# A change to a kernel

A Trainium2 kernel in raw Bass. Each change is traced through the code before it is run; then its result is given, and at the end why.

## The inputs

From the reference program:

~~~python
kernel_name = 'mk_gnn_resnorm_d2_gnn_r32_7be6f5'
~~~

The reference program's inputs, by name, type and shape:

~~~text
x: float32 [50000, 128]
src: int32 [50000]
dst: int32 [50000]
edge_attr_128: float32 [50000, 128]
L0_gnn_Wm1: float32 [256, 256]
L0_gnn_bm1: float32 [256]
L0_gnn_Wm2: float32 [256, 128]
L0_gnn_bm2: float32 [128]
L0_gnn_Wn: float32 [256, 128]
L0_gnn_bn: float32 [128]
L1_gnn_WQ: float32 [128, 128]
L1_gnn_WK: float32 [128, 128]
L1_gnn_WV: float32 [128, 128]
L1_gnn_WE: float32 [128, 128]
L1_gnn_gamma1: float32 [128]
L1_gnn_beta1: float32 [128]
L1_gnn_gamma2: float32 [128]
L1_gnn_beta2: float32 [128]
L1_gnn_W1: float32 [128, 256]
L1_gnn_b1: float32 [256]
L1_gnn_W2: float32 [256, 128]
L1_gnn_b2: float32 [128]
~~~

## The kernel

This version passes the check below. Parts that the changes do not touch are left out, as marked.

~~~python
from contextlib import ExitStack
import concourse.bass as bass
from concourse import mybir
F32 = mybir.dt.float32
I32 = mybir.dt.int32
ALU = mybir.AluOpType
ACT = mybir.ActivationFunctionType
AX = mybir.AxisListType
P = 128
D = 128
ROWS = 8
BLOCK = P * ROWS
HALF = BLOCK // 2
TILES = 4
GROUP = P * TILES
SPANS = (1, 2, 2, 3)
FIRST = (0, 1, 3, 5)
# ... lines 18 to 23 left out
HEADS = 8
DH = D // HEADS
AT = D + HEADS
LN_EPS = 1e-5
# ... lines 28 to 33 stand in the diff
    return table[bass.ds(base, SPANS[j] * P), :].rearrange("(p c) f -> p (c f)", c=SPANS[j])
def chunks_of(j):
    return slice(FIRST[j], FIRST[j] + SPANS[j])
def parts_of(n):
    whole = n - n % 16
    return [(a, b) for a, b in ((0, whole), (whole, n)) if b > a]
def loop(eng, first, end):
    if end > first:
        yield first
    if end > first + 1:
        with eng.Fori(first + 1, end) as i:
            yield i
def gate(g, eng):
    eng.sem_inc(g.gates[eng.engine], 1)
class Graph:
    def __init__(self, nc, ctx, args):
# ... lines 50 to 74 left out
        self.E = self.src.shape[0]
        self.BLOCKS = -(-self.N // BLOCK)
        self.GROUPS = -(-self.E // GROUP)
        self.NP = self.BLOCKS * BLOCK
# ... lines 79 to 88 stand in the diff
        def dram(name, shape, dt=F32):
            return nc.dram_tensor(name, shape, dt)
        self.gates = {eng.engine: ctx.enter_context(nc.semaphore(f"gate{n}"))
                      for n, eng in enumerate((nc.gpsimd, nc.sync, nc.vector))}
        self.sums = [dram(f"sums{t}", (self.NP + GROUP, D)) for t in range(2)]
        self.attn_sums = dram("attn_sums", (self.NP + GROUP, AT))
        self.x1_table = dram("x1_table", (self.NP, D))
        self.turned_table = dram("turned_table", (self.BLOCKS * P, BLOCK))
        self.offset_table = dram("offset_table", (self.EP,))
        self.base_table = dram("base_table", (self.GROUPS * TILES,), I32)
        def sb(name, shape, dt=F32):
            return ctx.enter_context(nc.sbuf_tensor(name, shape, dt))
        self.ident = sb("ident", [P, P])
# ... lines 102 to 121 left out
        self.windowed = sb("windowed", [1, 1], I32)
        self.window_row = sb("window_row", [P, CHUNKS])
        self.window_col = sb("window_col", [P, CHUNKS, P])
# ... lines 125 to 130 stand in the diff
    with ExitStack() as ctx:
        def sb(name, shape, dt=F32):
            return ctx.enter_context(nc.sbuf_tensor(name, shape, dt))
# ... lines 134 to 158 left out
        ps_offsets = ctx.enter_context(nc.psum_tensor("ps_offsets", [P, TILES, P], F32))
        ps_misses = ctx.enter_context(nc.psum_tensor("ps_misses", [P, 1], F32))
        ps_edges = ctx.enter_context(nc.psum_tensor("ps_edges", [P, 2, TILES, P], F32))
        ps_turn = ctx.enter_context(nc.psum_tensor("ps_turn", [P, 512], F32))
        ps_fold = ctx.enter_context(nc.psum_tensor("ps_fold", [P, 512], F32))
# ... lines 164 to 184 left out
        block = ctx.enter_context(nc.Block())
# ... lines 186 to 209 left out
        def _(sp):
            sp.wait_ge(filled, 2)
            for k, ends in enumerate((g.src, g.dst)):
                sp.dma_start(edge_rows[0:G, k, 0:3 * P].rearrange("g (j q) -> g j q", q=P),
                             ends[0:3 * g.QUARTER].rearrange("(j g q) -> g j q", j=3, q=P)
# ... lines 215 to 246 left out
        def _(act):
            for to, of in loads:
                act.dma_start(to, of, allow_slow_non_contiguous=True).then_inc(weights_loaded, 16)
# ... lines 250 to 253 left out
            act.copy(Wm2_turned[:, :], ps_turn[:, 0:2 * D]).then_inc(fold_inputs, 1)
# ... lines 255 to 281 left out
        def _(dve):
# ... lines 283 to 309 left out
            for j in range(TILES):
                ends = dve.tensor_scalar(window_ends[0:G, j:j + 1], base_rows[0:G, j:j + 1], float(SPANS[j] * P),
                                         None, ALU.add)
            ends.then_inc(misses_ready, 1)
# ... lines 314 to 337 left out
def start_sums(g):
    nc = g.nc
    with ExitStack() as ctx:
        def sb(name, shape, dt=F32):
            return ctx.enter_context(nc.sbuf_tensor(name, shape, dt))
# ... lines 343 to 346 left out
        x_in = [sb(f"x_in{b}", [P, BLOCK]) for b in range(2)]
        turned = [sb(f"turned{h}", [P, HALF]) for h in range(2)]
        new_sums = [sb(f"new_sums{b}", [P, BLOCK]) for b in range(2)]
# ... lines 350 to 352 left out
        ps_turn = [ctx.enter_context(nc.psum_tensor(f"ps_turn_a{h}", [P, 512], F32)) for h in range(2)]
        ps_sum = [ctx.enter_context(nc.psum_tensor(f"ps_sum_a{h}", [P, 512], F32)) for h in range(2)]
        x_loaded = [sem(f"x_loaded{b}") for b in range(2)]
        x_turned = [[sem(f"x_turned{b}{h}") for h in range(2)] for b in range(2)]
# ... lines 357 to 360 left out
        earlier_ready = sem("earlier_ready")
        spare_ready = sem("spare_ready")
        pieces = parts_of(g.TAIL_PARTS)
# ... lines 364 to 393 stand in the diff
                    pe.wait_ge(bias_added[h], n)
                    for r in range(4):
# ... lines 396 to 405 stand in the diff
                n = i * 2 + b
                for h in range(2):
                    act.wait_ge(x_turned[b][h], i + 1)
                    act.copy(turned[h][:, :], ps_turn[h][:, :]).then_inc(x_copied[h], 1)
            for i in loop(act, 0, g.BLOCKS // 2):
                body(i, 0)
                body(i, 1)
            body(g.BLOCKS // 2, 0)
        @block.vector
        def _(dve):
            def body(i, b):
                n = i * 2 + b
                for h in range(2):
                    dve.wait_ge(projected[h], n + 1)
                    dve.wait_ge(sums_stored[b], i * 16)
                    dve.tensor_tensor(
                        new_sums[b][:, h * HALF:(h + 1) * HALF].rearrange("p (r c) -> p r c", c=D),
                        ps_sum[h][:, :].rearrange("p (r c) -> p r c", c=D),
                        g.bn_all[:, :].unsqueeze(1).broadcast_to([P, 4, D]), ALU.add).then_inc(bias_added[h], 1)
            for i in loop(dve, 0, g.BLOCKS // 2):
                body(i, 0)
                body(i, 1)
            body(g.BLOCKS // 2, 0)
# ... lines 429 to 434 left out
        def _(pool):
# ... lines 436 to 441 left out
            def store(i, b):
                n = i * 2 + b
                for h in range(2):
                    pool.wait_ge(bias_added[h], n + 1)
                gate(g, pool)
                pool.dma_start(rows_of(g.sums[0], n * BLOCK), new_sums[b][:, :]).then_inc(sums_stored[b], 16)
            for i in loop(pool, 0, g.BLOCKS // 2):
                store(i, 0)
                store(i, 1)
            store(g.BLOCKS // 2, 0)
            for b in range(2):
                pool.wait_ge(sums_stored[b], 16 * ((g.BLOCKS + 1 - b) // 2))
    nc.clear_and_free_semaphores(sems)
    nc.all_engine_barrier()
def update_nodes(g, s, k):
    nc = g.nc
    n0 = k * g.BLOCKS
    slot0 = [k * ((g.BLOCKS + 1 - b) // 2) for b in range(2)]
    with ExitStack() as ctx:
        def sb(name, shape):
            return ctx.enter_context(nc.sbuf_tensor(f"{name}_u{k}", shape, F32))
        sums_in = [sb(f"sums_in{b}", [P, BLOCK]) for b in range(2)]
        turned = [sb(f"turned{h}", [P, HALF]) for h in range(2)]
        new_sums = [sb(f"new_sums{b}", [P, BLOCK]) for b in range(2)]
        ps_turn = [ctx.enter_context(nc.psum_tensor(f"ps_turn_u{k}{h}", [P, 512], F32)) for h in range(2)]
        ps_sum = [ctx.enter_context(nc.psum_tensor(f"ps_sum_u{k}{h}", [P, 512], F32)) for h in range(2)]
        block = ctx.enter_context(nc.Block())
        def over_blocks(eng, body):
            for i in loop(eng, 0, g.BLOCKS // 2):
                body(i * 2, i, 0)
                body(i * 2 + 1, i, 1)
            body(g.BLOCKS - 1, g.BLOCKS // 2, 0)
        @block.sync
        def _(sp):
            def load(n, i, b):
                sp.wait_ge(s["h_turned"][b][1], i + slot0[b])
                gate(g, sp)
                sp.dma_start(sums_in[b][:, :], rows_of(g.sums[k % 2], n * BLOCK)).then_inc(s["sums_loaded"][b], 16)
            over_blocks(sp, load)
        @block.scalar
        def _(act):
            def body(n, i, b):
                for h in range(2):
                    act.wait_ge(s["h_turned"][b][h], i + slot0[b] + 1)
                    act.activation(turned[h][:, :], ps_turn[h][:, :], ACT.Relu).then_inc(s["h_copied"][h], 1)
            over_blocks(act, body)
        @block.tensor
        def _(pe):
            def body(n, i, b):
                pe.wait_ge(s["sums_loaded"][b], (i + slot0[b]) * 16 + 16)
                for h in range(2):
                    pe.wait_ge(s["h_copied"][h], n + n0)
                    for r in range(4):
                        at = (4 * h + r) * D
                        mm = pe.transpose(ps_turn[h][:, r * P:(r + 1) * P], sums_in[b][:, at:at + D], g.ident[:, :])
                    mm.then_inc(s["h_turned"][b][h], 1)
                for h in range(2):
                    pe.wait_ge(s["h_copied"][h], n + n0 + 1)
                    pe.wait_ge(s["sum_ready"][h], n + n0)
                    for r in range(4):
                        mm = pe.matmul(ps_sum[h][:, r * D:(r + 1) * D], turned[h][:, r * P:(r + 1) * P],
                                       g.Wna_sb[:, :], start=True, stop=True)
                    mm.then_inc(s["h_projected"][h], 1)
# ... lines 505 to 507 left out
            def body(n, i, b):
                for h in range(2):
                    dve.wait_ge(s["h_projected"][h], n + n0 + 1)
                    dve.wait_ge(s["sums_stored"][b], (i + slot0[b]) * 16)
                    dve.tensor_tensor(
                        new_sums[b][:, h * HALF:(h + 1) * HALF].rearrange("p (r c) -> p r c", c=D),
                        ps_sum[h][:, :].rearrange("p (r c) -> p r c", c=D),
                        g.bn_all[:, :].unsqueeze(1).broadcast_to([P, 4, D]), ALU.add).then_inc(s["sum_ready"][h], 1)
            over_blocks(dve, body)
        @block.gpsimd
        def _(pool):
            def store(n, i, b):
                for h in range(2):
                    pool.wait_ge(s["sum_ready"][h], n + n0 + 1)
                gate(g, pool)
                pool.dma_start(rows_of(g.sums[(k + 1) % 2], n * BLOCK), new_sums[b][:, :]).then_inc(s["sums_stored"][b], 16)
# ... lines 524 to 549 left out
def wait_for_scatters(s, eng, b, groups):
    for j in range(TILES):
        eng.wait_ge(s["scattered"][b][j], 16 * groups)
# ... lines 553 to 624 left out
def find_target_rows(g, s, dve, runs, i, b, offsets, target_row):
    dve.wait_ge(s["offsets_loaded"][b], (i + runs) * 16 + 16)
    dve.wait_ge(s["target_rows_picked"][b], i + runs)
    for streams in ALIKE:
# ... lines 629 to 631 left out
        span, at, n = SPANS[some[0]], FIRST[some[0]], len(some)
# ... lines 633 to 641 left out
        last = dve.tensor_scalar(spread[b][:, chunks_of(j), :].rearrange("p c q -> p (c q)"),
                                 g.window_col[:, chunks_of(j), :].rearrange("p c q -> p (c q)"),
                                 g.offset_col[:, bass.ds(i * 2 + b, 1), j:j + 1].rearrange("p a t -> p (a t)"),
                                 None, ALU.is_equal)
# ... lines 646 to 651 left out
        last = dve.scalar_tensor_tensor(out=matches[:, j, :], in0=same[b][:, j, :], scalar=1.0,
                                        in1=g.earlier[:, :], op0=ALU.mult, op1=ALU.mult,
                                        accum_out=repeats[:, j:j + 1])
# ... lines 655 to 663 left out
def pass_messages(g, s, k, table, zeros=None):
# ... lines 665 to 667 left out
    with ExitStack() as ctx:
        def sb(name, shape, dt=F32):
            return ctx.enter_context(nc.sbuf_tensor(f"{name}_m{k}", shape, dt))
        def ps(name):
            return ctx.enter_context(nc.psum_tensor(f"{name}_m{k}", [P, 512], F32))
# ... lines 673 to 681 left out
        ps_turn = [ps(f"ps_turn{e}") for e in range(2)]
# ... lines 683 to 693 left out
        def place_of(j):
            u = 0 if j in halves[0] else 1
            at = 0 if j == halves[u][0] else SPANS[halves[u][0]]
# ... lines 697 to 699 left out
        def _(pool):
# ... lines 701 to 706 left out
            def window_result_of(b, j):
                u, at = place_of(j)
# ... lines 709 to 739 left out
        def _(pe):
# ... lines 741 to 788 left out
            def pick_targets(i, b, tiles):
# ... lines 790 to 793 left out
                for j in tiles:
                    to = ps_turn[1][:, j * P:(j + 1) * P]
# ... lines 796 to 803 left out
            def sum_windows(i, b):
# ... lines 805 to 808 left out
                for j in halves[0] + halves[1]:
                    u, at = place_of(j)
# ... lines 811 to 834 left out
        def _(act):
# ... lines 836 to 862 left out
            def general(act):
                for i in loop(act, 0, PAIRS):
# ... lines 865 to 870 left out
            def windowed(act):
# ... lines 872 to 883 left out
                for i in loop(act, 0, PAIRS - 1):
# ... lines 885 to 892 left out
        def _(dve):
# ... lines 894 to 897 left out
            def copy_targets():
                if k:
                    copy = dve.tensor_scalar(turned[1][:, :], ps_turn[1][:, :], 0.0, None, ALU.max)
                else:
                    copy = dve.tensor_copy(turned[1][:, :], ps_turn[1][:, :])
# ... lines 903 to 911 left out
            def general(dve):
                for i in loop(dve, 0, PAIRS):
# ... lines 914 to 920 left out
            def windowed(dve):
# ... lines 922 to 936 left out
                for i in loop(dve, 0, PAIRS - 1):
# ... lines 938 to 941 left out
            in_its_form(g, dve, general, windowed)
def over_blocks(g, eng, body):
    for i in loop(eng, 0, g.BLOCKS // 2):
# ... lines 945 to 959 stand in the diff
    last.then_inc(s["row_stats"], 1)
    dve.wait_ge(s["row_stats"], n + 1)
    gate(g, dve)
    for r in range(ROWS):
        last = dve.bn_aggr(moments[:, r, :], stats[:, r, :])
    last.then_inc(s["row_moments"], 1)
def finish_messages(g, s):
    nc = g.nc
    with ExitStack() as ctx:
        def sb(name, shape):
            return ctx.enter_context(nc.sbuf_tensor(f"{name}_f", shape, F32))
        sums_in = [sb(f"sums_in{b}", [P, BLOCK]) for b in range(2)]
        x_in = [sb(f"x_in{b}", [P, BLOCK]) for b in range(2)]
        total = [sb(f"total{b}", [P, BLOCK]) for b in range(2)]
# ... lines 974 to 977 left out
        minus_mean = sb("minus_mean", [P, ROWS, 1])
        x1 = [sb(f"x1{b}", [P, BLOCK]) for b in range(2)]
        pieces = parts_of(g.TAIL_PARTS)
# ... lines 981 to 1001 stand in the diff
                row_statistics(g, dve, s, total[b], stats, row_moments, n)
                dve.wait_ge(s["rooted"], n + 1)
                dve.reciprocal(inverse[:, :, :], root[:, :, :]).then_inc(s["inverted"], 1)
                dve.wait_ge(s["inverted"], n + 1)
# ... lines 1006 to 1034 stand in the diff
    return i + (b + by) // 2, (b + by) % 2
def attend(g, s):
    nc = g.nc
    PAIRS = g.GROUPS // 2
    with ExitStack() as ctx:
        def sb(name, shape, dt=F32):
            return ctx.enter_context(nc.sbuf_tensor(f"{name}_t", shape, dt))
        def ps(name, n=512):
            return ctx.enter_context(nc.psum_tensor(f"{name}_t", [P, n], F32))
# ... lines 1044 to 1067 left out
        def place_of(j):
            r = [j in streams for streams in rounds].index(True)
            at = sum(SPANS[k] for k in rounds[r] if k < j)
            return r, at
        ps_turn = ps("ps_turn")
# ... lines 1073 to 1077 left out
        block = ctx.enter_context(nc.Block())
        @block.gpsimd
        def _(pool):
            def end(b, j, e):
                at = e * TILES + j
                return gathered[b][e][:, j, :], g.x1_table[:, :], numbers[b][:, at:at + 1]
            def result_of(b, j):
                return g.attn_sums[:, :], targets_to[b][:, j:j + 1], result[b][:, j, :]
            def window_result_of(b, j):
                r, at = place_of(j)
                at += round_at[r]
                return g.attn_sums, window_sums[b][:, at:at + SPANS[j], :].rearrange("p c f -> p (c f)")
            in_its_form(
                g, pool,
                lambda eng: gather_and_scatter(g, s, eng, 0, lambda b, j: [end(b, j, 0), end(b, j, 1)],
                                               result_of, PAIRS),
                lambda eng: gather_and_add_windows(
                    g, s, eng, 0, lambda b, j: [end(b, j, e) for e in range(1 + (j in FETCHED))],
                    window_result_of, PAIRS))
        @block.sync
        def _(sp):
            def load_edges(i, b, last=False):
                n = i * 2 + b
                sp.wait_ge(s["edges_turned"][b], i)
                gate(g, sp)
                sp.dma_start(edges_in[b][:, 0:3, :],
                             g.edge_attr_128[0:3 * g.QUARTER, :].rearrange("(j e) c -> e j c", j=3)
                             [bass.ds(n * P, P), :, :]).then_inc(s["edges_loaded"][b], 16)
# ... lines 1106 to 1108 left out
                else:
                    count = g.TAIL_EDGES if last else P
                    sp.dma_start(edges_in[b][0:count, 3, :],
                                 g.edge_attr_128[bass.ds(n * P + 3 * g.QUARTER, count), :]
                                 ).then_inc(s["edges_loaded"][b], 16)
            def load(i, b, windowed, last=False):
                if windowed:
                    load_windows(g, s, sp, 0, i, b, g.x1_table, windows)
                load_edges(i, b, last)
                load_offsets(g, s, sp, 0, i, b, offsets, "target_rows_found" if windowed else "same_ready")
# ... lines 1119 to 1126 left out
        def _(pe):
# ... lines 1128 to 1176 left out
            def combine(i, b):
# ... lines 1178 to 1180 left out
                for j in range(TILES):
                    at = (j % 2) * AT
# ... lines 1183 to 1185 left out
            def sum_windows(i, b):
# ... lines 1187 to 1189 left out
                for r in range(3):
# ... lines 1191 to 1194 left out
                    for j in rounds[r]:
                        for c in range(SPANS[j]):
                            at = (place_of(j)[1] + c) * AT
# ... lines 1198 to 1230 left out
        def _(act):
            def copy_edges(i, b):
                act.wait_ge(s["edges_turned"][b], i + 1)
                act.copy(edges_t[:, :], ps_turn[:, :]).then_inc(s["edges_copied"], 1)
            def copy_sources(i, b):
                act.wait_ge(s["sources_turned"], i * 2 + b + 1)
                act.copy(sources_t[:, :], ps_turn[:, :]).then_inc(s["sources_copied"], 1)
# ... lines 1238 to 1312 left out
        def _(dve):
# ... lines 1314 to 1346 left out
            def general(dve):
                for i in loop(dve, 0, PAIRS):
# ... lines 1349 to 1354 left out
            def windowed(dve):
# ... lines 1356 to 1377 left out
                for i in loop(dve, 0, PAIRS - 2):
# ... lines 1379 to 1385 left out
def measure(g, dve, turned, n, h, last):
# ... lines 1387 to 1389 left out
    return dve.bn_stats(g.feature_stats[:, bass.ds(n * 2 + h, 1), :].rearrange("p a k -> p (a k)"), half)
def finish_attention(g, s):
    nc = g.nc
    with ExitStack() as ctx:
        def sb(name, shape, dt=F32):
            return ctx.enter_context(nc.sbuf_tensor(f"{name}_y", shape, dt))
        sums_in = [sb(f"sums_in{b}", [P, ROWS * AT]) for b in range(2)]
        x1_in = [sb(f"x1_in{b}", [P, BLOCK]) for b in range(2)]
        weight = sb("weight", [P, ROWS, HEADS])
        inverse = sb("inverse", [P, ROWS, HEADS])
        mean_v = [sb(f"mean_v{b}", [P, BLOCK]) for b in range(2)]
        turned = [sb(f"turned{b}", [P, BLOCK]) for b in range(2)]
        ps_turn = [ctx.enter_context(nc.psum_tensor(f"ps_turn_y{h}", [P, 512], F32)) for h in range(2)]
# ... lines 1403 to 1416 stand in the diff
                rows = sums_in[b][:, :].rearrange("p (r c) -> p r c", c=AT)
                dve.wait_ge(s["sums_loaded"][b], i * 16 + 16)
                dve.wait_ge(s["mean_ready"][1 - b], i + b)
                dve.tensor_scalar(weight[:, :, :], rows[:, :, D:AT], ATTN_EPS, None,
                                  ALU.add).then_inc(s["weights_summed"], 1)
                dve.wait_ge(s["weights_summed"], n + 1)
                dve.reciprocal(inverse[:, :, :], weight[:, :, :]).then_inc(s["inverted"], 1)
                dve.wait_ge(s["inverted"], n + 1)
                dve.wait_ge(s["y_turned"][b][1], i)
                dve.tensor_tensor(mean_v[b][:, :].rearrange("p (r h c) -> p r h c", r=ROWS, h=HEADS),
                                  rows[:, :, 0:D].rearrange("p r (h c) -> p r h c", h=HEADS),
                                  inverse[:, :, :].unsqueeze(3).broadcast_to([P, ROWS, HEADS, DH]),
                                  ALU.mult).then_inc(s["mean_ready"][b], 1)
            def measure_block(n, i, b, last, kept):
                for h in range(2):
                    dve.wait_ge(s["y_copied"][h], n + 1)
# ... lines 1433 to 1460 stand in the diff
                for h in range(2):
                    act.wait_ge(s["y_turned"][b][h], i + 1)
                    if not kept:
                        act.wait_ge(s["y_stored"][b], (i - g.RESIDENT // 2) * 16)
                        act.wait_ge(s["measured"][b], i)
                    act.copy(block_of(g, kept, n, turned[b])[:, h * HALF:(h + 1) * HALF],
                             ps_turn[h][:, :]).then_inc(s["y_copied"][h], 1)
            over_kept_blocks(g, act, body)
        @block.gpsimd
        def _(pool):
            def store(n, i, b, last, kept):
                if kept:
                    return
                for h in range(2):
                    pool.wait_ge(s["y_copied"][h], n + 1)
                gate(g, pool)
                pool.dma_start(g.turned_table[bass.ds(n * P, P), :], turned[b][:, :]).then_inc(s["y_stored"][b], 16)
            over_kept_blocks(g, pool, store)
            for b in range(2):
                pool.wait_ge(s["y_stored"][b], 16 * ((g.BLOCKS - g.RESIDENT + 1 - b) // 2))
# ... lines 1481 to 1495 left out
def feed_forward(g, s):
    nc = g.nc
    with ExitStack() as ctx:
        def sb(name, shape, dt=F32):
            return ctx.enter_context(nc.sbuf_tensor(f"{name}_z", shape, dt))
        def ps(name):
            return ctx.enter_context(nc.psum_tensor(f"{name}_z", [P, 512], F32))
# ... lines 1503 to 1505 left out
        y_in = [sb(f"y_in{b}", [P, BLOCK]) for b in range(2)]
        h_in = [sb(f"h_in{b}", [P, BLOCK]) for b in range(2)]
        hidden = [[sb(f"hidden{h}{m}", [P, HALF]) for m in range(2)] for h in range(2)]
        z = [sb(f"z{b}", [P, BLOCK]) for b in range(2)]
        ps_hidden = [[ps(f"ps_hidden{h}{m}") for m in range(2)] for h in range(2)]
        ps_out = [ps(f"ps_out{h}") for h in range(2)]
        block = ctx.enter_context(nc.Block())
        @block.sync
        def _(sp):
            def load(n, i, b, last, kept):
                if kept:
                    return
                sp.wait_ge(s["y_normed"][b], i)
                gate(g, sp)
                sp.dma_start(y_in[b][:, :], g.turned_table[bass.ds(n * P, P), :]).then_inc(s["y_loaded"][b], 16)
            over_kept_blocks(g, sp, load)
        @block.scalar
        def _(act):
            batch_norm_coefficients(g, None, act, s, 0, moments, scale, shift)
            act.wait_ge(s["bn_step"], 6)
            def body(n, i, b, last, kept):
                if not kept:
                    act.wait_ge(s["y_loaded"][b], (i - g.RESIDENT // 2) * 16 + 16)
                act.wait_ge(s["z_measured"][b], i)
                act.activation(h_in[b][:, :], block_of(g, kept, n, y_in[b]), ACT.Identity, bias=shift[:, 0:1],
                               scale=scale[:, 0:1]).then_inc(s["y_normed"][b], 1)
                for h in range(2):
                    act.wait_ge(s["ff_hidden"][h], n + 1)
                    act.activation(hidden[h][0][:, :], ps_hidden[h][0][:, :], ACT.Relu,
                                   bias=g.b1_col[:, 0:1]).then_inc(s["ff_rectified0"][h], 1)
            over_kept_blocks(g, act, body)
        @block.tensor
        def _(pe):
# ... lines 1539 to 1555 left out
            over_blocks(g, pe, body)
        @block.vector
        def _(dve):
            batch_norm_coefficients(g, dve, None, s, 0, moments, scale, shift)
            def body(n, i, b, last, kept):
                z_out = block_of(g, kept, n, z[b])
# ... lines 1562 to 1565 left out
                for h in range(2):
                    dve.wait_ge(s["ff_out"][h], n + 1)
                    if not kept:
                        dve.wait_ge(s["z_stored"][b], (i - g.RESIDENT // 2) * 16)
# ... lines 1570 to 1579 left out
        def _(pool):
            def store(n, i, b, last, kept):
                if kept:
                    return
                for h in range(2):
                    pool.wait_ge(s["z_ready"][h], n + 1)
                gate(g, pool)
                pool.dma_start(g.turned_table[bass.ds(n * P, P), :], z[b][:, :]).then_inc(s["z_stored"][b], 16)
            over_kept_blocks(g, pool, store)
            for b in range(2):
                pool.wait_ge(s["z_stored"][b], 16 * ((g.BLOCKS - g.RESIDENT + 1 - b) // 2))
def finish_output(g, s):
    nc = g.nc
    with ExitStack() as ctx:
        def sb(name, shape, dt=F32):
            return ctx.enter_context(nc.sbuf_tensor(f"{name}_o", shape, dt))
# ... lines 1596 to 1598 left out
        z_in = [sb(f"z_in{b}", [P, BLOCK]) for b in range(2)]
        x1_in = [sb(f"x1_in{b}", [P, BLOCK]) for b in range(2)]
        normed = [sb(f"normed{b}", [P, BLOCK]) for b in range(2)]
        total = [sb(f"total{b}", [P, BLOCK]) for b in range(2)]
# ... lines 1603 to 1607 left out
        rows_out = [sb(f"rows_out{b}", [P, BLOCK]) for b in range(2)]
        ps_turn = [ctx.enter_context(nc.psum_tensor(f"ps_turn_o{h}", [P, 512], F32)) for h in range(2)]
        pieces = parts_of(g.TAIL_PARTS)
        block = ctx.enter_context(nc.Block())
        @block.sync
        def _(sp):
            def load(n, i, b, last, kept):
                if not kept:
                    sp.wait_ge(s["z_normed"][b], i)
                    gate(g, sp)
                    sp.dma_start(z_in[b][:, :], g.turned_table[bass.ds(n * P, P), :]).then_inc(s["z_loaded"][b], 16)
                sp.wait_ge(s["residual_added"][b], i)
                gate(g, sp)
                sp.dma_start(x1_in[b][:, :], rows_of(g.x1_table, n * BLOCK)).then_inc(s["x1_loaded"][b], 16)
            over_kept_blocks(g, sp, load)
        @block.scalar
        def _(act):
            batch_norm_coefficients(g, None, act, s, 1, moments, scale, shift)
            act.wait_ge(s["bn_step"], 6)
            def norm(i, b, kept):
                if not kept:
                    act.wait_ge(s["z_loaded"][b], (i - g.RESIDENT // 2) * 16 + 16)
# ... lines 1630 to 1637 stand in the diff
                act.activation(root[:, :, :], row_moments[:, :, 1:2], ACT.Sqrt,
                               bias=g.eps_col[:, 0:1]).then_inc(s["rooted"], 1)
                if remain > 1:
                    norm(i + 1, b, kept)
                act.wait_ge(s["shifts_ready"], n + 1)
                act.wait_ge(s["out_stored"][b], i * 16)
                for r in range(ROWS):
                    row = slice(r * D, (r + 1) * D)
# ... lines 1646 to 1660 stand in the diff
                pe.wait_ge(s["z_normed"][b], i + 1)
                pe.wait_ge(s["residual_added"][1 - b], i + b)
                for h in range(2):
                    for r in range(4):
                        at = (4 * h + r) * D
                        mm = pe.transpose(ps_turn[h][:, r * D:(r + 1) * D], normed[b][:, at:at + D], g.ident[:, :])
                mm.then_inc(s["z_turned"], 1)
            over_blocks(g, pe, body)
        @block.vector
        def _(dve):
            batch_norm_coefficients(g, dve, None, s, 1, moments, scale, shift)
            def body(n, i, b, last):
                dve.wait_ge(s["z_turned"], n + 1)
                dve.wait_ge(s["x1_loaded"][b], i * 16 + 16)
                dve.wait_ge(s["shifts_ready"], n)
                dve.wait_ge(s["normed"][b], i)
                for h in range(2):
                    cols = slice(h * HALF, (h + 1) * HALF)
                    add = dve.tensor_tensor(total[b][:, cols], ps_turn[h][:, :], x1_in[b][:, cols], ALU.add)
                add.then_inc(s["residual_added"][b], 1)
                dve.wait_ge(s["residual_added"][b], i + 1)
                row_statistics(g, dve, s, total[b], stats, row_moments, n)
# ... lines 1683 to 1688 left out
            over_blocks(g, dve, body)
        @block.gpsimd
        def _(pool):
            def store(n, i, b, last):
                pool.wait_ge(s["normed"][b], i + 1)
                gate(g, pool)
                for a, z in pieces if last else [(0, P)]:
                    pool.dma_start(rows_of(g.out, n * BLOCK + a * ROWS, (z - a) * ROWS), rows_out[b][a:z, :]
                                   ).then_inc(s["out_stored"][b], 16)
            over_blocks(g, pool, store)
            pool.wait_ge(s["out_stored"][0], 16 * (g.BLOCKS // 2 + len(pieces)))
            pool.wait_ge(s["out_stored"][1], 16 * (g.BLOCKS // 2))
def gnn_then_transformer(nc, **args):
    with ExitStack() as ctx:
# ... lines 1703 to 1726 left out
        with nc.sbuf_tensor("zeros", [P, TILES * AT], F32) as zeros:
            with nc.Block() as block:
# ... lines 1729 to 1732 left out
                def _(sp):
                    sp.wait_ge(messages["zeros_made"], 1)
                    gate(g, sp)
                    for sums in g.sums:
                        sp.dma_start(rows_of(sums, g.SPARE_ROWS, GROUP, TILES), zeros[:, 0:TILES * D]
                                     ).then_inc(messages["zeros_stored"], 16)
                    sp.dma_start(rows_of(g.attn_sums, g.SPARE_ROWS, GROUP, TILES), zeros[:, :]
# ... lines 1740 to 1746 left out
        finish_messages(g, sems("f", "sums_loaded x_loaded x1_stored residual_added normed",
                                "row_stats row_moments rooted inverted shifts_ready"))
        attend(g, sems("t", "gathered numbers_ready result_ready same_ready offsets_loaded edges_loaded "
                            "windows_loaded target_rows_found target_rows_picked edges_turned "
                            "combined spread_ready",
                       "part_copied edges_copied sources_turned sources_copied targets_turned targets_copied kv_projected "
# ... lines 1753 to 1759 stand in the diff
                             "bn_step"))
        finish_output(g, sems("o", "z_loaded x1_loaded z_normed out_stored residual_added normed",
                              "bn_step z_turned row_stats row_moments rooted inverted shifts_ready"))
# ... lines 1763 to 1781 left out
~~~

## The check

Each version is built for the chip and then run in the instruction-level simulator with its race detector on. The run must end, and the outputs must be finite and agree with the reference within bounds. A version can fail by a data race, a semaphore race, a deadlock, NaN or inf, wrong values, a read of memory that it has not written, or a refusal by the build. The simulator fills memory that was never written with NaN and refuses most reads of bytes that still belong to an earlier tile.

## Change 1, to the kernel above

~~~diff
--- before.py
+++ after.py
@@ -28,6 +28,7 @@
 BN_EPS = 1e-5
 ATTN_EPS = 1e-6
 CLIP = 5.0
+NOT_KEPT, KEPT, KEPT_LATE = range(3)
 def rows_of(table, first, n=BLOCK, rows=ROWS):
     return table[bass.ds(first, n), :].rearrange("(p r) c -> p (r c)", r=rows)
 def window_of(table, base, j):
@@ -79,10 +80,13 @@
         self.EP = self.GROUPS * GROUP
         self.QUARTER = self.GROUPS * P
         self.TAIL_PARTS = (self.N - (self.BLOCKS - 1) * BLOCK) // ROWS
-        self.RESIDENT = min(34, self.BLOCKS - 3)
+        self.EARLY = 24
+        self.RESIDENT = 34
         self.TAIL_EDGES = self.E - 3 * self.QUARTER - (self.GROUPS - 2) * P
         self.FILL_ROW = self.N
         self.SPARE_ROWS = self.NP
+        assert self.EARLY % 2 == 0 and self.RESIDENT % 2 == 0
+        assert self.EARLY < self.RESIDENT < self.BLOCKS - 1
         assert self.N % ROWS == 0 and self.BLOCKS % 2 == 1 and self.BLOCKS > 2
         assert self.GROUPS == 2 * self.BLOCKS and 0 < self.TAIL_EDGES < P
         assert self.FILL_ROW < self.NP and self.N >= WINDOW
@@ -125,6 +129,7 @@
         self.earlier = sb("earlier", [P, P])
         self.to_spare = sb("to_spare", [P, self.GROUPS, TILES])
         self.feature_stats = sb("feature_stats", [P, self.GROUPS, 6])
+        self.kept = sb("kept", [P, self.EARLY, BLOCK])
 def setup(g):
     nc = g.nc
     G = g.GROUPS
@@ -364,30 +369,27 @@
         block = ctx.enter_context(nc.Block())
         @block.sync
         def _(sp):
-            def load(i, b, last=False):
-                n = i * 2 + b
-                sp.wait_ge(x_turned[b][1], i)
-                gate(g, sp)
+            def load(n, i, b, last, kept):
+                if not kept:
+                    sp.wait_ge(x_turned[b][1], i)
+                    gate(g, sp)
                 if last:
                     for a, z in pieces:
                         sp.dma_start(x_in[b][a:z, :], rows_of(g.x, n * BLOCK + a * ROWS, (z - a) * ROWS)
                                      ).then_inc(x_loaded[b], 16)
                 else:
-                    sp.dma_start(x_in[b][:, :], rows_of(g.x, n * BLOCK)).then_inc(x_loaded[b], 16)
-            for i in loop(sp, 0, g.BLOCKS // 2):
-                load(i, 0)
-                load(i, 1)
-            load(g.BLOCKS // 2, 0, last=True)
+                    sp.dma_start(block_of(g, kept, n, x_in[b]), rows_of(g.x, n * BLOCK)).then_inc(x_loaded[b], 16)
+            over_early_blocks(g, sp, load)
         @block.tensor
         def _(pe):
-            def body(i, b, last=False):
-                n = i * 2 + b
+            def body(n, i, b, last, kept):
+                x_rows = block_of(g, kept, n, x_in[b])
                 pe.wait_ge(x_loaded[b], i * 16 + 16 * (len(pieces) if last else 1))
                 for h in range(2):
                     pe.wait_ge(x_copied[h], n)
                     for r in range(4):
                         at = (4 * h + r) * D
-                        mm = pe.transpose(ps_turn[h][:, r * P:(r + 1) * P], x_in[b][:, at:at + D], g.ident[:, :])
+                        mm = pe.transpose(ps_turn[h][:, r * P:(r + 1) * P], x_rows[:, at:at + D], g.ident[:, :])
                     mm.then_inc(x_turned[b][h], 1)
                 for h in range(2):
                     pe.wait_ge(x_copied[h], n + 1)
@@ -396,10 +398,7 @@
                         mm = pe.matmul(ps_sum[h][:, r * D:(r + 1) * D], turned[h][:, r * P:(r + 1) * P],
                                        g.Wna_sb[:, :], start=True, stop=True)
                     mm.then_inc(projected[h], 1)
-            for i in loop(pe, 0, g.BLOCKS // 2):
-                body(i, 0)
-                body(i, 1)
-            body(g.BLOCKS // 2, 0, last=True)
+            over_early_blocks(g, pe, body)
         @block.scalar
         def _(act):
             def body(i, b):
@@ -945,15 +944,32 @@
         body(i * 2, i, 0, False)
         body(i * 2 + 1, i, 1, False)
     body(g.BLOCKS - 1, g.BLOCKS // 2, 0, True)
+def kept_ranges(g, late=True):
+    ends = [(g.EARLY // 2, KEPT), (g.BLOCKS // 2, NOT_KEPT)]
+    if late:
+        ends.insert(1, (g.RESIDENT // 2, KEPT_LATE))
+    first = 0
+    for end, kept in ends:
+        yield first, end, kept
+        first = end
+def over_early_blocks(g, eng, body):
+    for first, end, kept in kept_ranges(g, late=False):
+        for i in loop(eng, first, end):
+            body(i * 2, i, 0, False, kept)
+            body(i * 2 + 1, i, 1, False, kept)
+    body(g.BLOCKS - 1, g.BLOCKS // 2, 0, True, NOT_KEPT)
 def over_kept_blocks(g, eng, body):
-    for first, end, kept in ((0, g.RESIDENT // 2, True), (g.RESIDENT // 2, g.BLOCKS // 2, False)):
-        if end > first:
-            for i in loop(eng, first, end):
-                body(i * 2, i, 0, False, kept)
-                body(i * 2 + 1, i, 1, False, kept)
-    body(g.BLOCKS - 1, g.BLOCKS // 2, 0, True, False)
+    for first, end, kept in kept_ranges(g):
+        for i in loop(eng, first, end):
+            body(i * 2, i, 0, False, kept)
+            body(i * 2 + 1, i, 1, False, kept)
+    body(g.BLOCKS - 1, g.BLOCKS // 2, 0, True, NOT_KEPT)
 def block_of(g, kept, n, buffer):
-    return g.kept[:, bass.ds(n, 1), :].rearrange("p a c -> p (a c)") if kept else buffer[:, :]
+    if kept == KEPT:
+        return g.kept[:, bass.ds(n, 1), :].rearrange("p a c -> p (a c)")
+    if kept == KEPT_LATE:
+        return g.kept_late[:, bass.ds(n - g.EARLY, 1), :].rearrange("p a c -> p (a c)")
+    return buffer[:, :]
 def row_statistics(g, dve, s, total, stats, moments, n):
     for r in range(ROWS):
         last = dve.bn_stats(stats[:, r, :], total[:, r * D:(r + 1) * D])
@@ -981,21 +997,25 @@
         block = ctx.enter_context(nc.Block())
         @block.sync
         def _(sp):
-            def load(n, i, b, last):
+            def load(n, i, b, last, kept):
                 sp.wait_ge(s["residual_added"][b], i)
                 gate(g, sp)
                 sp.dma_start(sums_in[b][:, :], rows_of(g.sums[0], n * BLOCK)).then_inc(s["sums_loaded"][b], 16)
+                if kept:
+                    return
                 for a, z in pieces if last else [(0, P)]:
                     sp.dma_start(x_in[b][a:z, :], rows_of(g.x, n * BLOCK + a * ROWS, (z - a) * ROWS)
                                  ).then_inc(s["x_loaded"][b], 16)
-            over_blocks(g, sp, load)
+            over_early_blocks(g, sp, load)
         @block.vector
         def _(dve):
-            def body(n, i, b, last):
+            def body(n, i, b, last, kept):
                 dve.wait_ge(s["sums_loaded"][b], i * 16 + 16)
-                dve.wait_ge(s["x_loaded"][b], i * 16 + 16 * (len(pieces) if last else 1))
+                if not kept:
+                    dve.wait_ge(s["x_loaded"][b], (i - g.EARLY // 2) * 16 + 16 * (len(pieces) if last else 1))
                 dve.wait_ge(s["normed"][b], i)
-                dve.scalar_tensor_tensor(out=total[b][:, :], in0=sums_in[b][:, :], scalar=0.0, in1=x_in[b][:, :],
+                dve.scalar_tensor_tensor(out=total[b][:, :], in0=sums_in[b][:, :], scalar=0.0,
+                                         in1=block_of(g, kept, n, x_in[b]),
                                          op0=ALU.max, op1=ALU.add).then_inc(s["residual_added"][b], 1)
                 dve.wait_ge(s["residual_added"][b], i + 1)
                 dve.wait_ge(s["shifts_ready"], n)
@@ -1006,29 +1026,32 @@
                 dve.scalar_tensor_tensor(out=minus_mean[:, :, :], in0=row_moments[:, :, 0:1], scalar=-1.0,
                                          in1=inverse[:, :, :], op0=ALU.mult,
                                          op1=ALU.mult).then_inc(s["shifts_ready"], 1)
-            over_blocks(g, dve, body)
+            over_early_blocks(g, dve, body)
         @block.scalar
         def _(act):
-            def body(n, i, b, last):
+            def body(n, i, b, last, kept):
+                x1_rows = block_of(g, kept, n, x1[b])
                 act.wait_ge(s["row_moments"], n + 1)
                 act.wait_ge(s["normed"][1 - b], i + b)
                 act.activation(root[:, :, :], row_moments[:, :, 1:2], ACT.Sqrt,
                                bias=g.eps_col[:, 0:1]).then_inc(s["rooted"], 1)
                 act.wait_ge(s["shifts_ready"], n + 1)
-                act.wait_ge(s["x1_stored"][b], i * 16)
+                if not kept:
+                    act.wait_ge(s["x1_stored"][b], i * 16)
                 for r in range(ROWS):
                     row = slice(r * D, (r + 1) * D)
-                    last_row = act.activation(x1[b][:, row], total[b][:, row], ACT.Identity,
+                    last_row = act.activation(x1_rows[:, row], total[b][:, row], ACT.Identity,
                                               bias=minus_mean[:, r, :], scale=inverse[:, r, :])
                 last_row.then_inc(s["normed"][b], 1)
-            over_blocks(g, act, body)
+            over_early_blocks(g, act, body)
         @block.gpsimd
         def _(pool):
-            def store(n, i, b, last):
+            def store(n, i, b, last, kept):
                 pool.wait_ge(s["normed"][b], i + 1)
                 gate(g, pool)
-                pool.dma_start(rows_of(g.x1_table, n * BLOCK), x1[b][:, :]).then_inc(s["x1_stored"][b], 16)
-            over_blocks(g, pool, store)
+                pool.dma_start(rows_of(g.x1_table, n * BLOCK), block_of(g, kept, n, x1[b])
+                               ).then_inc(s["x1_stored"][b], 16)
+            over_early_blocks(g, pool, store)
             for b in range(2):
                 pool.wait_ge(s["x1_stored"][b], 16 * ((g.BLOCKS + 1 - b) // 2))
 def ahead(i, b, by):
@@ -1403,14 +1426,16 @@
         block = ctx.enter_context(nc.Block())
         @block.sync
         def _(sp):
-            def load(n, i, b, last):
+            def load(n, i, b, last, kept):
                 sp.wait_ge(s["mean_ready"][b], i)
                 gate(g, sp)
                 sp.dma_start(sums_in[b][:, :], rows_of(g.attn_sums, n * BLOCK)).then_inc(s["sums_loaded"][b], 16)
+                if kept:
+                    return
                 sp.wait_ge(s["y_turned"][b][1], i)
                 gate(g, sp)
                 sp.dma_start(x1_in[b][:, :], rows_of(g.x1_table, n * BLOCK)).then_inc(s["x1_loaded"][b], 16)
-            over_blocks(g, sp, load)
+            over_early_blocks(g, sp, load)
         @block.vector
         def _(dve):
             def body(n, i, b):
@@ -1433,28 +1458,31 @@
                     measured = measure(g, dve, block_of(g, kept, n, turned[b]), n, h, last)
                 measured.then_inc(s["measured"][b], 1)
             body(0, 0, 0)
-            for first, end, kept in ((0, g.RESIDENT // 2, True), (g.RESIDENT // 2, g.BLOCKS // 2, False)):
-                if end > first:
-                    for i in loop(dve, first, end):
-                        body(i * 2 + 1, i, 1)
-                        measure_block(i * 2, i, 0, False, kept)
-                        body(i * 2 + 2, i + 1, 0)
-                        measure_block(i * 2 + 1, i, 1, False, kept)
-            measure_block(g.BLOCKS - 1, g.BLOCKS // 2, 0, True, False)
+            for first, end, kept in kept_ranges(g):
+                for i in loop(dve, first, end):
+                    body(i * 2 + 1, i, 1)
+                    measure_block(i * 2, i, 0, False, kept)
+                    body(i * 2 + 2, i + 1, 0)
+                    measure_block(i * 2 + 1, i, 1, False, kept)
+            measure_block(g.BLOCKS - 1, g.BLOCKS // 2, 0, True, NOT_KEPT)
         @block.tensor
         def _(pe):
-            def body(n, i, b, last):
+            def body(n, i, b, last, kept):
+                x1_rows = block_of(g, kept, n, x1_in[b])
                 pe.wait_ge(s["mean_ready"][b], i + 1)
-                pe.wait_ge(s["x1_loaded"][b], i * 16 + 16)
+                if not kept:
+                    pe.wait_ge(s["x1_loaded"][b], (i - g.EARLY // 2) * 16 + 16)
                 for h in range(2):
                     pe.wait_ge(s["y_copied"][h], n)
                     for r in range(4):
                         at = (4 * h + r) * D
                         to = ps_turn[h][:, r * P:(r + 1) * P]
-                        pe.matmul(to, x1_in[b][:, at:at + D], g.ident[:, :], start=True, stop=False)
-                        mm = pe.matmul(to, mean_v[b][:, at:at + D], g.ident[:, :], start=False, stop=True)
+                        pe.matmul(to, x1_rows[:, at:at + D], g.ident[:, :], start=True, stop=False,
+                                  is_transpose=True)
+                        mm = pe.matmul(to, mean_v[b][:, at:at + D], g.ident[:, :], start=False, stop=True,
+                                       is_transpose=True)
                     mm.then_inc(s["y_turned"][b][h], 1)
-            over_blocks(g, pe, body)
+            over_early_blocks(g, pe, body)
         @block.scalar
         def _(act):
             def body(n, i, b, last, kept):
@@ -1630,8 +1658,8 @@
                 act.wait_ge(s["residual_added"][b], i)
                 act.activation(normed[b][:, :], block_of(g, kept, i * 2 + b, z_in[b]), ACT.Identity, bias=shift[:, 0:1],
                                scale=scale[:, 0:1]).then_inc(s["z_normed"][b], 1)
-            norm(0, 0, True)
-            norm(0, 1, True)
+            norm(0, 0, KEPT)
+            norm(0, 1, KEPT)
             def body(n, i, b, remain, kept):
                 act.wait_ge(s["row_moments"], n + 1)
                 act.wait_ge(s["normed"][1 - b], i + b)
@@ -1646,15 +1674,13 @@
                     last_row = act.activation(rows_out[b][:, row], total[b][:, row], ACT.Identity,
                                               bias=minus_mean[:, r, :], scale=inverse[:, r, :])
                 last_row.then_inc(s["normed"][b], 1)
-            for first, end, kept in ((0, g.RESIDENT // 2 - 1, True),
-                                     (g.RESIDENT // 2 - 1, g.BLOCKS // 2 - 1, False)):
-                if end > first:
-                    for i in loop(act, first, end):
-                        body(i * 2, i, 0, 4, kept)
-                        body(i * 2 + 1, i, 1, 3, kept)
-            body(g.BLOCKS - 3, g.BLOCKS // 2 - 1, 0, 2, False)
-            body(g.BLOCKS - 2, g.BLOCKS // 2 - 1, 1, 1, False)
-            body(g.BLOCKS - 1, g.BLOCKS // 2, 0, 0, False)
+            for first, end, kept in kept_ranges(g):
+                for i in loop(act, max(first - 1, 0), end - 1):
+                    body(i * 2, i, 0, 4, kept)
+                    body(i * 2 + 1, i, 1, 3, kept)
+            body(g.BLOCKS - 3, g.BLOCKS // 2 - 1, 0, 2, NOT_KEPT)
+            body(g.BLOCKS - 2, g.BLOCKS // 2 - 1, 1, 1, NOT_KEPT)
+            body(g.BLOCKS - 1, g.BLOCKS // 2, 0, 0, NOT_KEPT)
         @block.tensor
         def _(pe):
             def body(n, i, b, last):
@@ -1753,7 +1779,7 @@
                        "kv_copied queries_projected multiplied edges_projected edges_used scored scaled clipped weights_ready "
                        "values_weighted table_loaded", tiles="scattered"))
         clear()
-        g.kept = ctx.enter_context(nc.sbuf_tensor("kept", [P, g.RESIDENT, BLOCK], F32))
+        g.kept_late = ctx.enter_context(nc.sbuf_tensor("kept_late", [P, g.RESIDENT - g.EARLY, BLOCK], F32))
         finish_attention(g, sems("y", "sums_loaded x1_loaded y_copied y_stored mean_ready measured",
                                  "weights_summed inverted", "y_turned"))
         feed_forward(g, sems("z", "y_loaded y_normed ff_hidden ff_rectified0 ff_rectified1 z_ready ff_out z_stored z_measured",
~~~

### Trace

1. The hunks in order.
 - Constants `NOT_KEPT, KEPT, KEPT_LATE = 0, 1, 2`.
 - `EARLY = 24`, `RESIDENT = 34`, and asserts on parity and order.
 - `g.kept` [128, 24, 1024] F32 is allocated in Graph, 96 KiB per partition, for the whole kernel.
 - `start_sums`: SP loads x into `block_of(...)`. For kept blocks the `x_turned` wait and the gate go. PE reads `x_rows`. Semaphores are `x_loaded[b]` and `x_turned[b][h]`.
 - New helpers `kept_ranges` and `over_early_blocks`; `block_of` gets three cases.
 - `finish_messages`: kept blocks skip the x load, the `x_loaded` wait and the `x1_stored` wait. x1 is written over x in `g.kept`.
 - `finish_attention`: kept blocks skip the x1 load. PE reads `g.kept`, and both matmuls gain `is_transpose=True`.
 - `finish_output`: the norm loops run over three ranges.
 - `kept_late` [128, 10, 1024], 40 KiB, replaces the former `kept`.

2. Helpers. `loop(eng, 0, 12)` yields i = 0 and then a Fori over 1..11, so KEPT covers blocks 0..23. With late, (12, 17) covers blocks 24..33 at `n - g.EARLY` = 0..9, inside the 10 slots. The final range starts at i = 17, or at 12 without late. The tail is NOT_KEPT. `NOT_KEPT` is 0, so `if not kept` still selects as before. Indices close.

3. Space. Blocks after `attend` hold 96 + 40 = 136 KiB, equal to the former 34 × 4 KiB. What grows is the demand in setup, `start_sums`, the message passes, `update_nodes`, `finish_messages` and `attend`, by 96 KiB. `start_sums` shows about 8 + 4 + 8 KiB of its own, and `finish_messages` 32 KiB plus small tiles. The allocations of `attend` and `pass_messages` are partly left out, so their totals cannot be formed. This stays open with no sign of an overflow.

4. `start_sums`, SP first trips. The load is now:
 `if not kept: sp.wait_ge(x_turned[b][1], i); gate(g, sp)`
 `sp.dma_start(block_of(g, kept, n, x_in[b]), ...).then_inc(x_loaded[b], 16)`.
 For i = 0..11 nothing stops SP. It issues block 0 on `x_loaded[0]`, 1 on `x_loaded[1]`, 2 on `x_loaded[0]`, and so on up to 23. Destinations are distinct slots of `g.kept`, so no byte is overwritten.

5. Question: does PE's wait still identify one DMA? PE runs `pe.wait_ge(x_loaded[b], i * 16 + 16 * (... else 1))`. For block 0 that is `x_loaded[0] >= 16`. In the old code the second load into slot 0 waited for `x_turned[0][1] >= 1`, which follows PE's wait for 16. At most one regular load per semaphore was therefore outstanding.
 Now blocks 0, 2, 4, ..., 22 can all be outstanding on `x_loaded[0]`, with 12 × 16 = 192 increments to come. The Trainium skill's DMA page says a DMA's 16 increments come from engines that finish independently, that completion is not FIFO per issuing engine, and that two in-flight DMAs sharing a semaphore let the earlier wait pass too soon. For instance, 15 from block 0 plus 1 from block 2 gives 16 while part of block 0 is missing.

6. Is there another line that orders them? The SP queue has no wait between the kept loads, and the gate, which only increments a semaphore in any case, is skipped too. The `x_copied` waits in PE come after `x_loaded` and concern `ps_turn[h]` and `turned[h]`. Only i = 0 is outside the Fori; a Fori back edge gives SP no wait on DMA completion in the printed lines. So no line ties increment values 1..16 to block 0. A middle trip, i = 6, b = 1: the wait is 112, while up to 192 may be posted by loads 0..11 of that parity. The same ambiguity holds.
 Only i = 11 (wait 192) is unambiguous: the i = 12 load needs `x_turned[b][1] >= 12`, so all 192 are kept loads. The fault is a wait met by different increments, and behind it PE may read parts of `g.kept` not yet written.

7. Tail of `start_sums`. At i = `BLOCKS // 2` the wait is i × 16 + 16 × len(pieces), and SP has waited for `x_turned[0][1] >= i`. This is a sum over all pieces and closes.

8. `finish_messages`, x side. Kept blocks read `g.kept`, written by DMAs in `start_sums`. PE there waited for every load up to the totals, and `nc.all_engine_barrier()` follows. Non-kept `x_loaded` counts restart at i = 12 with (12 − 12) × 16 + 16 = 16, matching the loads issued, and each load still waits for `residual_added[b] >= i`. Closed.

9. `finish_messages`, x1 over x. ACT writes block n's `x1_rows` after `row_moments >= n + 1`, which DVE reaches after its own `residual_added` wait, and so after `total` was formed from that block. No later reader needs x.
 Stores on `x1_stored[b]` for the 12 kept blocks of each parity may overlap. Do they repeat the fault? The first waiter is i = 12 with 192; the 13th store needs `normed[b] >= 13`, which comes after that wait. All 12 have landed when it passes, and from there one store is outstanding. Pool's end wait takes the total. Closed, unlike step 5.

10. `finish_attention`. For kept block n, PE reads half h of `g.kept`, then increments `y_turned[b][h]`; ACT waits for `y_turned[b][h] >= i + 1` before copying into that same half. PE's reads of half 1 are in other columns. `x1_loaded` for i = 12 waits 16, and that load waits for `y_turned[b][1] >= 12`, so one is outstanding. KEPT_LATE blocks read `x1_in[b]` and write `kept_late`. Closed.

11. `is_transpose=True` on an accumulating pair. Both operands and PSUM are F32. The PSUM page says that 1- and 2-byte transposes never accumulate, while an fp32 transpose sets its bits; its account of writes without `first_mm` excepts only the 1- or 2-byte ones from adding. The fp32 pair therefore plausibly sums x1 and mean_v transposed. How the simulator treats the pair is not printed, so a small doubt remains, in a phase later than `start_sums`.

12. `finish_output`. The ranges become (0, 11), (11, 16) and (16, `BLOCKS // 2 - 1`), each norming i + 1: 1..11 from `kept`, 12..16 from `kept_late`, then 17 on from `z_in`. This matches the storage. Closed.

13. Weighing. Step 5 is met on the first pass over the nodes and is present by structure on every schedule, since SP issues two same-semaphore loads with nothing between them. The doubts of steps 3 and 11 are weaker. The forecast is that the semaphore check objects to PE's wait on `x_loaded[b]`; a data race on `g.kept` is the consequence behind it.

Verdict before the run: it fails with a semaphore race (chance of passing: 20 in 100).

### Result

The version was refused by the build.

~~~text
AssertionError: a register-held lhsT / LDWEIGHTS address is not supported with float32 operands
  line 383, in start_sums: @block.tensor
  line 401, in _: over_early_blocks(g, pe, body)
  line 958, in over_early_blocks: body(i * 2, i, 0, False, kept)
  line 392, in body: mm = pe.transpose(ps_turn[h][:, r * P:(r + 1) * P], x_rows[:, at:at + D], g.ident[:, :])
~~~

## Trying a fix

The build refuses a float32 stationary operand whose address sits in a register. In `start_sums`, `x_rows` is `g.kept[:, bass.ds(n, 1), :]`, and `pe.transpose` takes it as lhsT. Trip i = 0 has a fixed n; trips 1..11 come from `Fori`, so n is a register. The old `x_in[b]` was fixed. The first matmul in `finish_attention` repeats the slip with `x1_rows`. PE needs addresses known at build time for blocks 0..23. Plain Python trips in `over_early_blocks` serve both phases without copies or new semaphores, and other engines keep their loops. Behind this refusal stands step 5's separate fault: 12 loads share `x_loaded[b]` unordered. The `x_turned` wait must return for kept blocks, leaving one load outstanding per semaphore.

~~~diff
--- before.py
+++ after.py
@@ -371,7 +371,6 @@
         def _(sp):
             def load(n, i, b, last, kept):
-                if not kept:
-                    sp.wait_ge(x_turned[b][1], i)
-                    gate(g, sp)
+                sp.wait_ge(x_turned[b][1], i)
+                gate(g, sp)
                 if last:
                     for a, z in pieces:
@@ -955,5 +954,6 @@
 def over_early_blocks(g, eng, body):
     for first, end, kept in kept_ranges(g, late=False):
-        for i in loop(eng, first, end):
+        unrolled = kept and eng.engine == g.nc.tensor.engine
+        for i in range(first, end) if unrolled else loop(eng, first, end):
             body(i * 2, i, 0, False, kept)
             body(i * 2 + 1, i, 1, False, kept)
~~~

PE now sees integer n for every block kept in `g.kept`, in both phases, with the same counts per block. Each load waits until PE has passed its wait for the previous load of that parity, so 16 new increments belong to one DMA. Open risks are the 96 KiB held through `attend`, whose allocations are partly left out, the accumulating float32 `is_transpose` pair, and PE's longer instruction stream. The first two weigh most. Chance of passing: 77 in 100.

The patched version passed the check.

The run confirms that Python trips on PE clear the refusal; the patched version was not run on a chip. The patch cures that fault. It gives up PE's `Fori` for kept blocks and SP's free issue of their loads. The hunk that restores the wait, the first in the diff, was never left out of a run that got past the build, so the race is not shown by a run. "The `x_turned` wait must return" is too strong: a semaphore per kept load would also separate the counts.

## Why change 1 failed

The rule that decides the case comes from the message: the build takes no register-held lhsT address with float32 operands. Before the change `x_in[b][:, at:at + D]` and `x1_in[b][:, at:at + D]` were chosen by the Python numbers b, h and r, so their addresses were fixed. The other engines may keep their loops, since the rule names only lhsT / LDWEIGHTS. The build stopped before `finish_attention`, so a refusal there is likely but was not shown.

On a chip. The build refuses this version, so no program exists and nothing reaches a chip.

The trace in hindsight. Step 4 traced SP and steps 5 and 6 PE's waits, but no step asked whether PE may take `x_rows[:, at:at + D]` from `bass.ds(n, 1)` inside a Fori. Step 2 checked that the slots are in range and wrote "Indices close" without asking whether n is a Python number or a register. Step 10 passed the same operand in `finish_attention`, and step 11 looked only at `is_transpose`. The printed code showed the change of kind: `loop` yields a Fori variable, and the old stationary operand had a fixed slice.

The shared-semaphore hazard of steps 4 to 6 was not run, because the build stopped first. It rests on the Trainium skill's DMA page: a later load's increments are ordered neither after PE's wait nor after the increments that the wait counts. The patched version restores the wait and its gate for every block, so it lacks the hazard. Step 13's forecast of the first failure was wrong. The doubts of steps 3 and 11 end, for the check, with the patched version, which keeps the 96 KiB of `g.kept` and `is_transpose=True` and passed.

To carry over. When a change replaces a fixed buffer by a slot indexed with a loop variable, check each engine's operand for whether the address becomes register-held; by the message, a float32 lhsT / LDWEIGHTS operand needs a fixed address, so on that engine the loop is unrolled, as in the patched version, or the operand stays in a fixed buffer, as in the kernel before the change.
